# Transformer block: causal linear attention, softmax attention and four-expert feed-forward

A Trainium2 kernel in raw Bass, and a series of changes to it. Each change is traced through the code, then its result is given.

The kernel handles eight batches of 512 tokens by 128 channels, with five engine programs that synchronise through counted semaphores. `run` pipelines two batches: `front(b, ffn)` does normalisation and both attentions of batch b, and each `ffn(part)` call in it emits part of the expert layer of batch b - 1 through `back`. The tensor engine fills PSUM buffers `pp`, `ps`, `po` and `px`; the Activation and Vector engines read them into SBUF, Pool masks the diagonal blocks of `p2` and adds `x1` and `z` into `yout`, and the sync engine moves data. `wait(eng, s, b, n)` asks for `b * gains[s] + n`, plus a start value for `down_read`, so each semaphore with a gain must rise by that gain once per batch. Before a buffer is refilled, its writer waits for the count that its last reader raises.

## The inputs

The reference program's inputs, by name, type and shape:

~~~text
L0_attn_x: float32 [8, 512, 128]
L0_attn_Wq: float32 [128, 128]
L0_attn_Wk: float32 [128, 128]
L0_attn_Wv: float32 [128, 128]
L0_attn_Wo: float32 [128, 128]
L0_attn_gn_weight: float32 [128]
L0_attn_gn_bias: float32 [128]
L0_ffn_n1_w: float32 [128]
L0_ffn_n2_w: float32 [128]
L0_ffn_wq: float32 [128, 128]
L0_ffn_wk: float32 [128, 128]
L0_ffn_wv: float32 [128, 128]
L0_ffn_wo: float32 [128, 128]
L0_ffn_qn_w: float32 [8]
L0_ffn_kn_w: float32 [8]
L0_ffn_gate_w: float32 [4, 128]
L0_ffn_e0_up: float32 [256, 128]
L0_ffn_e0_down: float32 [128, 256]
L0_ffn_e1_w1: float32 [256, 128]
L0_ffn_e1_w2: float32 [256, 128]
L0_ffn_e1_down: float32 [128, 256]
L0_ffn_e2_l1: float32 [256, 128]
L0_ffn_e2_l2: float32 [256, 256]
L0_ffn_e2_l3: float32 [256, 256]
L0_ffn_e2_l4: float32 [128, 256]
L0_ffn_e3_down: float32 [128, 128]
L0_ffn_e3_up: float32 [256, 128]
L0_ffn_e3_out: float32 [128, 256]
~~~

## The kernel

This version passes the check below. Parts that the changes do not touch are left out, as marked.

~~~python
import numpy as np
from contextlib import ExitStack
import concourse.bass as bass
from concourse import mybir
B, T, C = 8, 512, 128
H, D = 16, 8
NT = T // 128
G, J = 4, 4
SW = 32
SHIFT = 3 * D
M0 = 32
CM = C - M0
E = 4
HID = 256
EPS_LN, EPS_RMS = 1e-5, 1.1920929e-07
NEG = -1e30
FMAX = float(np.finfo(np.float32).max)
RSQRT_SEED = 0x5F3759DF
P_QKV1 = 0
P_STK1 = 2
P_SC1 = 6
P_N1 = 14
P_QKV2 = 16
P_STK2 = 18
P_MAX = 22
MAX_UNITS = [(qt, kt, gp) for qt in range(NT) for kt in range(qt + 1) for gp in range(2)]
# ... lines 27 to 30 left out
P_UNITS = P_N2 + 2
# ... lines 32 to 34 left out
PARTS = 9
FRONT_STEPS, BACK_STEPS, N_CONSTS = 88, 28, 9
def tables():
# ... lines 38 to 53 left out
    return {
# ... lines 55 to 61 left out
        "t_first": np.tile((np.arange(E)[None, :] < np.arange(E)[:, None]).astype(f).reshape(1, E * E), (128, 1)),
    }
def build(nc, A):
    f32, f32r, bf16, i32 = mybir.dt.float32, mybir.dt.float32r, mybir.dt.bfloat16, mybir.dt.int32
    ALU, ACT, AX = mybir.AluOpType, mybir.ActivationFunctionType, mybir.AxisListType
    ctx = ExitStack()
    with ctx:
        def sb(name, shape, dt=f32):
            return ctx.enter_context(nc.sbuf_tensor(name, shape, dt))
        def pb(name, shape):
            return ctx.enter_context(nc.psum_tensor(name, shape, f32))
        def sem(name):
            return ctx.enter_context(nc.semaphore(name))
# ... lines 75 to 121 left out
        rcp = sb("rcp", [128, NT, H])
        xfT = sb("xfT", [128, T])
        gl = sb("gl", [128, 8, NT, E])
        mxm = sb("mxm", [128, NT, H])
        bsum = sb("bsum", [128, 3, NT])
        beats = sb("beats", [128, 3, NT, E, E])
        gsum = sb("gsum", [128, 4, NT])
        wts = sb("wts", [128, NT, E])
        hA = sb("hA", [128, 2, T])
        hB = sb("hB", [128, 2, T])
        h0 = sb("h0", [128, 2, T])
        h1 = sb("h1", [128, 2, T])
        h3a = sb("h3a", [128, T])
        h3 = sb("h3", [128, 2, T])
        sil = hB
        yout = sb("yout", [128, NT, C])
        pp = [pb(f"pair{i}", [128, 2, 512]) for i in range(2)]
        ps = pb("single", [128, 512])
        po = pb("outs", [128, 512])
        px = [pb(f"expert{i}", [128, 512]) for i in range(2)]
        waits_carried = {nc.vector: sem("waits_carried_dve"), nc.gpsimd: sem("waits_carried_pool")}
        gains = {}
        starts = {}
        def counted(name, gain):
            s = sem(name)
            gains[s] = gain
            return s
        loaded = sem("loaded")
        pool_made = sem("pool_made")
        consts_ready = sem("consts_ready")
        x_loaded = counted("x_loaded", 16)
        out_stored = counted("out_stored", 16)
        pair_filled = counted("pair_filled", P_UNITS)
        single_filled = counted("single_filled", S_UNITS)
        weighed = counted("weighed", NT + len(RUNS2))
        expert_filled = counted("expert_filled", X_UNITS)
        nat_ready = counted("nat_ready", 4)
        chT_ready = counted("chT_ready", 5)
        rotated = counted("rotated", 2)
        v_ready = counted("v_ready", 4)
        qk_ready = counted("qk_ready", 1)
        high_ready = counted("high_ready", 4)
# ... lines 164 to 183 left out
        mT_ready = counted("mT_ready", 1)
        exp_done = counted("exp_done", len(SC2_UNITS))
        diag_done = counted("diag_done", len(RUNS2))
        n2_read = counted("n2_read", 2)
        y_ready = counted("y_ready", 1)
        ysq_ready = counted("ysq_ready", 1)
        base_ready = counted("base_ready", 1)
        logits_read = counted("logits_read", 1)
        logits_ready = counted("logits_ready", 1)
        gexp_ready = counted("gexp_ready", 1)
        h_ready = counted("h_ready", 13)
        h1_ready = counted("h1_ready", 2)
        down_read = counted("down_read", NT)
        starts[down_read] = NT
        front_step = counted("front_step", FRONT_STEPS)
        back_step = counted("back_step", BACK_STEPS)
        def wait(eng, s, b, n):
            n += starts.get(s, 0)
            if not isinstance(b, int) or b * gains[s] + n > 0:
                eng.wait_ge(s, b * gains[s] + n)
        def apart(eng):
            eng.sem_inc(waits_carried[eng], 1)
        def heads(ap):
            return ap.rearrange("p t (h d) -> p (t h) d", d=D)
        def bc(ap, n):
            return ap.unsqueeze(len(ap.shape)).broadcast_to(list(ap.shape) + [n])
        pair_read = {}
        for m in range(2):
            pair_read[P_QKV1 + m] = [(v_ready, m + 1)]
            pair_read[P_N1 + m] = [(o1_copied, m + 1)]
            pair_read[P_QKV2 + m] = [(qkv2_read, m + 1)]
            pair_read[P_N2 + m] = [(n2_read, m + 1)]
            for layer, u in enumerate((P_STK1, P_STK2)):
                pair_read[u + 2 * m] = [(stack_a, 2 * layer + m + 1)]
                pair_read[u + 2 * m + 1] = [(stack_b, 2 * layer + m + 1)]
        for n in range(2 * NT):
            pair_read[P_SC1 + n] = [(p1_ready, n + 1)]
        for n in range(len(MAX_UNITS)):
            pair_read[P_MAX + n] = [(max_read, n + 1)]
        for n in range(len(SC2_UNITS)):
            pair_read[P_SC2 + n] = [(exp_done, n + 1)]
        single_read = {S_XN: (chT_ready, 1), S_QT: (qT_ready, 1), S_CROSS: (cross_ready, 1), S_ON: (chT_ready, 2),
                       S_WO1: (x1_ready, 1), S_H: (chT_ready, 3), S_MT: (mT_ready, 1), S_AO: (chT_ready, 4),
                       S_WO2: (y_ready, 1), S_XF: (chT_ready, 5)}
        for t in range(NT - 1):
            single_read[S_ST + t] = (state_read, t + 1)
        expert_read = {X_GATE: (logits_read, 1), X_D3: (h_ready, 3)}
        for m in range(2):
            for u, n in ((X_L1, 1), (X_L2, 4), (X_U3, 6), (X_L3, 8), (X_U0, 10)):
                expert_read[u + m] = (h_ready, n + m)
            expert_read[X_E1 + 2 * m] = (h_ready, 12 + m)
            expert_read[X_E1 + 2 * m + 1] = (h1_ready, m + 1)
        for t in range(NT):
            expert_read[X_DN + t] = (down_read, t + 1)
        def before(b, u, back, units):
            return (b, u - back) if u >= back else (b - 1, u - back + units)
        block = ctx.enter_context(nc.Block())
        def run(eng, front, back):
            front(0, lambda part: None)
            with eng.Fori(1, B) as b:
                front(b, lambda part: back(b - 1, part))
            for part in range(PARTS):
                back(B - 1, part)
        @block.tensor
        def _(pe):
            def pair(b, u):
                bb, prev = before(b, u, 2, P_UNITS)
                if not (isinstance(bb, int) and bb < 0):
                    for s, n in pair_read[prev]:
                        wait(pe, s, bb, n)
                return pp[u % 2]
            def single(b, u):
                bb, prev = before(b, u, 1, S_UNITS)
                if not (isinstance(bb, int) and bb < 0):
                    wait(pe, single_read[prev][0], bb, single_read[prev][1])
            def expert(b, u):
                bb, prev = before(b, u, 2, X_UNITS)
                wait(pe, expert_read[prev][0], bb, expert_read[prev][1])
                return px[u % 2]
            def channels_first(b, u):
                single(b, u)
                for t in range(NT):
                    last = nc.tensor.transpose(ps[:, t * 128:(t + 1) * 128], nat[:, t, :], ident[:])
                last.then_inc(single_filled, 1)
            def qkv(b, u, w):
                for m in range(2):
                    dst = pair(b, u + m)
                    for t in range(2 * m, 2 * m + 2):
                        last = nc.tensor.matmul(dst[:, t % 2, 0:3 * C], chT[:, t * 128:(t + 1) * 128], w[:],
                                                start=True, stop=True)
                    last.then_inc(pair_filled, 1)
            def stacks(b, u, layer):
                for s in range(2):
                    wait(pe, high_ready, b, 2 * layer + s + 1)
                    wait(pe, low_ready, b, 2 * layer + s + 1)
                    for gp in range(2):
                        dst = pair(b, u + 2 * s + gp)
                        for gg in range(2):
                            for t in range(NT):
                                src = stack[:, s, t, J * (2 * gp + gg):J * (2 * gp + gg) + J, :]
                                last = nc.tensor.transpose(dst[:, gg, t * 128:(t + 1) * 128],
                                                           src.rearrange("p j s -> p (j s)").bitcast(f32), ident[:])
                        last.then_inc(pair_filled, 1)
            def tokens_first(b, u, block_of):
                for m in range(2):
                    dst = pair(b, u + m)
                    for t in range(2 * m, 2 * m + 2):
                        for k in range(4):
                            last = nc.tensor.transpose(dst[:, t % 2, k * 128:(k + 1) * 128], block_of(t, k), ident[:])
                    last.then_inc(pair_filled, 1)
            def output(b, u, w, n):
                single(b, u)
                for t in range(NT):
                    last = nc.tensor.matmul(ps[:, t * n:(t + 1) * n], chT[:, t * 128:(t + 1) * 128], w[:],
                                            start=True, stop=True)
                last.then_inc(single_filled, 1)
            def front(b, ffn):
                wait(pe, nat_ready, b, 1)
# ... lines 302 to 308 left out
                for t in range(NT):
                    last = nc.tensor.transpose(ps[:, t * 128:(t + 1) * 128], qk[:, 0, t, :], ident[:])
                last.then_inc(single_filled, 1)
                wait(pe, v_ready, b, 2)
                for t in range(NT - 1):
                    single(b, S_ST + t)
                    nc.tensor.matmul(ps[:, 0:C], qk[:, 1, t, :], v1[:, t, :], start=True, stop=True)\
                        .then_inc(single_filled, 1)
                stacks(b, P_STK1, 0)
                single(b, S_CROSS)
                wait(pe, qT_ready, b, 1)
                wait(pe, state_ready, b, 2)
                for t in range(1, NT):
                    last = nc.tensor.matmul(ps[:, t * 128:(t + 1) * 128], state[:, t - 1, :],
                                            qT[:, t * 128:(t + 1) * 128], start=True, stop=True)
                last.then_inc(single_filled, 1)
                ffn(2)
                wait(pe, stack_a, b, 2)
                wait(pe, stack_b, b, 2)
                wait(pe, qx_ready, b, 4 * 16)
                def scores(t):
                    for gp in range(2):
                        dst = pair(b, P_SC1 + 2 * t + gp)
                        for gg in range(2):
                            g = 2 * gp + gg
                            last = nc.tensor.matmul(dst[:, gg, :], ks[:, g, t * 128:(t + 1) * 128],
                                                    qx[:, g, :, t * 128:(t + 1) * 128], start=True, stop=True)
                        last.then_inc(pair_filled, 1)
                def weigh_retained(t):
                    wait(pe, oT_ready, b, t)
                    wait(pe, p1_ready, b, 2 * t + 2)
                    for g in range(G):
                        last = nc.tensor.matmul(po[32 * g:32 * g + 32, :], v1[:, t, 32 * g:32 * g + 32],
                                                p1[:, t % 2, g, :, :], start=True, stop=True)
                    last.then_inc(weighed, 1)
# ... lines 344 to 359 left out
                wait(pe, chT_ready, b, 3)
                qkv(b, P_QKV2, w2)
                ffn(6)
                stacks(b, P_STK2, 1)
# ... lines 364 to 367 left out
                for n, (qt, kt, gp) in enumerate(MAX_UNITS):
                    dst = pair(b, P_MAX + n)
                    for gg in range(2):
                        g = 2 * gp + gg
# ... lines 372 to 378 left out
                for t in range(NT):
                    last = nc.tensor.transpose(ps[0:H, t * 128:(t + 1) * 128], mneg[:, t, :], ident[:])
                last.then_inc(single_filled, 1)
                ffn(8)
                wait(pe, qx_ready, b, 8 * 16)
                wait(pe, shift_ready, b, 4 * 16)
                wait(pe, v_ready, b, 4)
                def weigh(i):
                    g, kt = RUNS2[i]
                    if kt == 0:
                        wait(pe, oT_ready, b, 4 + g)
                    wait(pe, exp_done, b, max(n for n, u in enumerate(SC2_UNITS) if u[0] == i) + 1)
                    wait(pe, diag_done, b, i + 1)
                    for j in range(J):
                        last = nc.tensor.matmul(po[32 * j:32 * j + 32, kt * 128:T], v2[:, kt, (D + 1) * (J * g + j):(D + 1) * (J * g + j) + SW],
                                                p2[:, i % 2, j, kt * 128:T], start=kt == 0, stop=kt == NT - 1,
                                                skip_group_check=True)
                    last.then_inc(weighed, 1)
                for n, (i, qt, m) in enumerate(SC2_UNITS):
                    g, kt = RUNS2[i]
                    dst = pair(b, P_SC2 + n)
                    for q in range(m):
                        last = nc.tensor.matmul(dst[:, q, :], ks[:, g, kt * 128:(kt + 1) * 128],
                                                qx[:, g, :, (qt + q) * 128:(qt + q + 1) * 128], start=True, stop=True)
                    last.then_inc(pair_filled, 1)
                    if qt == kt and i > 0:
                        weigh(i - 1)
                weigh(len(RUNS2) - 1)
# ... lines 407 to 415 left out
                def up(u, w, src, blocks):
                    n = w.shape[-1] // blocks
                    for m in range(n // 128):
                        dst = expert(b, u + m)
                        for k in range(blocks):
                            last = nc.tensor.matmul(dst[:, :], w[:, k * n + m * 128:k * n + (m + 1) * 128],
                                                    src(k), start=k == 0, stop=k == blocks - 1)
                        last.then_inc(expert_filled, 1)
# ... lines 424 to 460 left out
            pe.wait_ge(loaded, 16 * len(ww))
            pe.wait_ge(consts_ready, N_CONSTS)
            run(pe, front, back)
        @block.scalar
        def _(act):
            A_ = nc.scalar.activation
            def pair(b, u):
                wait(act, pair_filled, b, u + 1)
                return pp[u % 2]
            def high_parts(b, layer):
                for s in range(2):
                    src = qk[:, s].rearrange("p t (h d) -> p (t h) d", d=D)
                    dst = stack[:, s].rearrange("p t h s -> p (t h) s")
                    step = (1, 2)[s]
                    dst = dst.rearrange("p a (r d) -> p a r d", d=D)[:, :, 0:step + 1:step, :]
                    A_(dst, src.unsqueeze(2).broadcast_to([128, NT * H, 2, D]), ACT.Copy).then_inc(high_ready, 1)
            def stacks(b, u):
                for s, dst in enumerate((qs, ks)):
                    src = pair(b, u + 2 * s)
                    A_(dst[:, 0:2, :], src[:, :, :], ACT.Copy).then_inc(stack_a, 1)
            def front(b, ffn):
                wait(act, single_filled, b, S_XN + 1)
                A_(chT[:, :], ps[:, :], ACT.Copy).then_inc(chT_ready, 1)
                ffn(0)
                ffn(1)
                for m in range(2):
                    wait(act, rotated, b, m + 1)
                    src = pp[(P_QKV1 + m) % 2]
                    A_(v1[:, 2 * m:2 * m + 2, :], src[:, :, 2 * C:3 * C], ACT.Copy).then_inc(v_ready, 1)
                wait(act, qk_ready, b, 1)
                high_parts(b, 0)
                wait(act, single_filled, b, S_QT + 1)
                wait(act, base_ready, b, 0)
                A_(qT[:, :], ps[:, :], ACT.Copy).then_inc(qT_ready, 1)
                stacks(b, P_STK1)
                wait(act, single_filled, b, S_CROSS + 1)
                A_(cross[:, 128:T], ps[:, 128:T], ACT.Copy).then_inc(cross_ready, 1)
                ffn(2)
                for m in range(2):
                    src = pair(b, P_N1 + m)
                    for t in range(2):
                        view = src[:, t, :].rearrange("p (j g k d) -> p j g k d", j=J, g=G, k=J)
                        for j in range(J):
                            i = A_(o1[:, 2 * m + t, :].rearrange("p (g j d) -> p g j d", g=G, j=J)[:, :, j, :],
                                   view[:, j, :, j, :], ACT.Copy)
                    i.then_inc(o1_copied, 1)
                ffn(3)
                wait(act, centred, b, 1)
                A_(sq[:, :, 0:C], o1[:, :, :], ACT.Square).then_inc(squared, 1)
                ffn(4)
                wait(act, single_filled, b, S_ON + 1)
                A_(chT[:, :], ps[:, :], ACT.Identity, scale=ww["w_gn"][:, 0:1], bias=ww["w_gn"][:, 1:2])\
                    .then_inc(chT_ready, 1)
                ffn(5)
                wait(act, single_filled, b, S_H + 1)
                A_(chT[:, :], ps[:, :], ACT.Copy, scale=ww["w_n12"][:, 0:1]).then_inc(chT_ready, 1)
                for m in range(2):
                    src = pair(b, P_QKV2 + m)
                    A_(sq[:, 2 * m:2 * m + 2, :], src[:, :, 0:2 * C], ACT.Square).then_inc(sq2_ready, 1)
                    A_(v2h[:, 2 * m:2 * m + 2, :, 0:D], src[:, :, 2 * C:3 * C].rearrange("p t (h d) -> p t h d", d=D),
                       ACT.Copy).then_inc(v_ready, 1)
                ffn(6)
                wait(act, qkv2_read, b, 2)
                high_parts(b, 1)
                stacks(b, P_STK2)
                ffn(7)
                wait(act, single_filled, b, S_MT + 1)
                A_(mT[:, :], ps[0:H, :], ACT.Copy).then_inc(mT_ready, 1)
                for n, (i, qt, m) in enumerate(SC2_UNITS):
                    src = pair(b, P_SC2 + n)
                    g, kt = RUNS2[i]
                    if qt == kt:
                        wait(act, weighed, b, NT + i - 1)
                    dst = p2[:, i % 2, :, qt * 128:(qt + m) * 128].rearrange("p j (q n) -> p q j n", n=128)
                    A_(dst, src[:, 0:m, :].rearrange("p q (j n) -> p q j n", j=J), ACT.Exp, scale=float(D) ** -0.5)\
                        .then_inc(exp_done, 1)
                wait(act, single_filled, b, S_AO + 1)
                A_(chT[:, :], ps[:, :], ACT.Copy).then_inc(chT_ready, 1)
                wait(act, y_ready, b, 1)
                for t in range(NT):
                    i = A_(sq[:, t, 0:C], z[:, t, :], ACT.Square, accum_out=gsum[:, 0, t:t + 1])
                i.then_inc(ysq_ready, 1)
                wait(act, single_filled, b, S_XF + 1)
                A_(xfT[:, :], ps[:, :], ACT.Copy, scale=ww["w_n12"][:, 1:2]).then_inc(chT_ready, 1)
            def back(b, part):
                def hidden(u, dst, func):
                    wait(act, expert_filled, b, u + 1)
                    A_(dst, px[u % 2][:, :], func).then_inc(h_ready, 1)
                if part == 0:
                    wait(act, logits_ready, b, 1)
                    A_(gl[:, 3], gl[:, 2], ACT.Exp).then_inc(gexp_ready, 1)
                if part == 1:
# ... lines 553 to 569 left out
                if part == 7:
                    hidden(X_E1 + 2, sil[:, 1, :], ACT.Silu)
            act.wait_ge(loaded, 16 * len(ww))
            act.wait_ge(consts_ready, N_CONSTS)
            run(act, front, back)
        @block.vector
        def _(dve):
            V = nc.vector
            done = {}
            def step(b, ins, s=front_step):
                ins.then_inc(s, 1)
                done[s] = done.get(s, 0) + 1
                wait(dve, s, b, done[s])
            def pair(b, u):
                wait(dve, pair_filled, b, u + 1)
                return pp[u % 2]
            def rsqrt(b, n):
                v, i, y, t = rs_v[:, 0:n], rs_i[:, 0:n], rs_y[:, 0:n], rs_t[:, 0:n]
                step(b, V.tensor_scalar(i, v.bitcast(i32), 1, None, ALU.logical_shift_right))
                step(b, V.tensor_scalar(y.bitcast(i32), i, -1, RSQRT_SEED, ALU.mult, ALU.add))
                for _ in range(3):
                    step(b, V.tensor_tensor(t, y, y, ALU.mult))
                    step(b, V.scalar_tensor_tensor(t, t, -0.5, v, ALU.mult, ALU.mult))
                    step(b, V.scalar_tensor_tensor(y, t, 1.5, y, ALU.add, ALU.mult))
            def moments(b, src):
                for t in range(NT):
                    i = V.bn_stats(stats[:, t, :], src[:, t, :])
                step(b, i)
                apart(dve)
                for t in range(NT):
                    i = V.bn_aggr(mv[:, t, :], stats[:, t, :])
                step(b, i)
                step(b, V.tensor_scalar(rs_v[:, 0:NT], mv[:, :, 1], EPS_LN, None, ALU.add))
                rsqrt(b, NT)
            def low_parts(b, layer):
                for s in range(2):
                    wait(dve, high_ready, b, 2 * layer + s + 1)
                    src = qk[:, s].rearrange("p t (h d) -> p (t h) d", d=D)
                    st = stack[:, s].rearrange("p t h s -> p (t h) s")
                    at = (2 * D, D)[s]
                    V.tensor_tensor(st[:, :, at:at + D], src, st[:, :, 0:D].bitcast(f32), ALU.subtract)\
                        .then_inc(low_ready, 1)
            def stacks(b, u):
                for s, dst in enumerate((qs, ks)):
                    src = pair(b, u + 2 * s + 1)
                    V.tensor_copy(dst[:, 2:4, :], src[:, :, :]).then_inc(stack_b, 1)
            def front(b, ffn):
                done[front_step] = 0
                wait(dve, x_loaded, b, 16)
                moments(b, x)
                wait(dve, single_filled, b, 0)
                for t in range(NT):
                    i = V.tensor_scalar(nat[:, t, :], x[:, t, :], mv[:, t, 0:1], rs_y[:, t:t + 1],
                                        ALU.subtract, ALU.mult)
                i.then_inc(nat_ready, 1)
                ffn(0)
                for m in range(2):
                    src = pair(b, P_QKV1 + m)[:, :, 0:2 * C]
                    tt = slice(2 * m, 2 * m + 2)
                    V.tensor_tensor(sq[:, tt, :], src, cos_t[:, tt, :], ALU.mult)
                    halves = lambda ap, k: ap.rearrange("p t (h d) -> p t h d", d=D)[:, :, :, 4 * k:4 * k + 4]
                    for k in range(2):
                        i = V.tensor_tensor(halves(rot[:, tt, :], k), halves(src, 1 - k), halves(sin_t[:, tt, :], k),
                                            ALU.mult)
                    i.then_inc(rotated, 1)
                wait(dve, rotated, b, 2)
                V.tensor_tensor(qk[:].rearrange("p s t c -> p t s c"), sq.rearrange("p t (s c) -> p t s c", s=2),
                                rot.rearrange("p t (s c) -> p t s c", s=2), ALU.add).then_inc(qk_ready, 1)
                wait(dve, qk_ready, b, 1)
                low_parts(b, 0)
                for t in range(NT - 1):
                    wait(dve, single_filled, b, S_ST + t + 1)
                    dst = state[:, 0, :] if t == 0 else state_in[:, :]
                    V.tensor_tensor(dst, ps[:, 0:C], ww["t_state"][:], ALU.mult).then_inc(state_read, 1)
# ... lines 644 to 650 left out
                def masked(t):
                    for gp in range(2):
                        src = pair(b, P_SC1 + 2 * t + gp)
                        if gp == 0:
                            wait(dve, weighed, b, t - 1)
                        dst = p1[:, t % 2, 2 * gp:2 * gp + 2].rearrange("p g j n -> p (g j) n")
                        V.tensor_tensor(dst, src[:].rearrange("p g (j n) -> p (g j) n", j=J),
                                        tri[:].unsqueeze(1).broadcast_to([128, 2 * J, 128]), ALU.mult)\
                            .then_inc(p1_ready, 1)
                def add_states(t):
                    wait(dve, weighed, b, t + 1)
                    V.tensor_tensor(oT[:, t, :].rearrange("p (j n) -> p j n", j=J),
                                    po[:].rearrange("p (j n) -> p j n", j=J),
                                    cross[:, t * 128:(t + 1) * 128].unsqueeze(1).broadcast_to([128, J, 128]),
                                    ALU.add).then_inc(oT_ready, 1)
# ... lines 666 to 683 left out
                ffn(4)
                wait(dve, single_filled, b, S_WO1 + 1)
                V.tensor_tensor(x1[:], x[:], ps[:].rearrange("p (t c) -> p t c", t=NT), ALU.add).then_inc(x1_ready, 1)
                wait(dve, x1_ready, b, 1)
# ... lines 688 to 692 left out
                step(b, V.tensor_scalar(rs_v[:, 0:NT], rs_t[:, 0:NT], EPS_RMS, None, ALU.add))
                rsqrt(b, NT)
                step(b, V.tensor_tensor(r12, r1, rs_y[:, 0:NT], ALU.mult))
                for t in range(NT):
                    i = V.tensor_scalar(nat[:, t, :], x1[:, t, :], mv[:, t, 0:1], r12[:, t:t + 1],
                                        ALU.subtract, ALU.mult)
                i.then_inc(nat_ready, 1)
                for t in range(NT):
                    i = V.tensor_scalar(z[:, t, :], x1[:, t, :], mv[:, t, 0:1], r1[:, t:t + 1],
                                        ALU.subtract, ALU.mult)
                step(b, i)
                ffn(5)
                wait(dve, sq2_ready, b, 2)
                step(b, V.tensor_reduce(rs_t[:, :], sq.rearrange("p t (h d) -> p (t h) d", d=D), AX.X, ALU.add))
                step(b, V.tensor_scalar(rs_v[:, :], rs_t[:, :], 1.0 / D, EPS_RMS, ALU.mult, ALU.add))
                rsqrt(b, 2 * NT * H)
                ry = rs_y[:].rearrange("p (t s h) -> p t s h", t=NT, s=2)
                step(b, V.tensor_tensor(rw.rearrange("p t (h d) -> p t h d", d=D), bc(ry[:, :, 0, :], D),
                                        wqk[:].unsqueeze(1).unsqueeze(1).broadcast_to([128, NT, H, D]), ALU.mult))
                for m in range(2):
                    wait(dve, v_ready, b, 2 + m + 1)
                    src = pp[(P_QKV2 + m) % 2]
                    tt = slice(2 * m, 2 * m + 2)
                    V.tensor_tensor(qk[:, 0, tt, :], src[:, :, 0:C], rw[:, tt, :], ALU.mult)
                    V.tensor_tensor(qk[:, 1, tt, :].rearrange("p t (h d) -> p t h d", d=D),
                                    src[:, :, C:2 * C].rearrange("p t (h d) -> p t h d", d=D),
                                    bc(ry[:, tt, 1, :], D), ALU.mult).then_inc(qkv2_read, 1)
                wait(dve, qkv2_read, b, 2)
                ffn(6)
                low_parts(b, 1)
                stacks(b, P_STK2)
                ffn(7)
                for n, (qt, kt, gp) in enumerate(MAX_UNITS):
                    src = pair(b, P_MAX + n)
                    V.tensor_reduce(mxp[:, qt, kt, 2 * J * gp:2 * J * (gp + 1)],
                                    src[:].rearrange("p g (j n) -> p (g j) n", j=J), AX.X, ALU.max).then_inc(max_read, 1)
                wait(dve, max_read, b, len(MAX_UNITS))
                for qt in range(NT):
                    i = V.tensor_reduce(mxm[:, qt, :], mxp[:, qt, 0:qt + 1, :].rearrange("p k h -> p h k"), AX.X, ALU.max)
                step(b, i)
                V.tensor_scalar(mneg[:].rearrange("p t (j g) -> p t g j", g=G),
                                mxm[:].rearrange("p t (g j) -> p t g j", j=J), -1.0, None, ALU.mult).then_inc(mneg_ready, 1)
# ... lines 735 to 738 left out
                for m in range(2):
                    src = pair(b, P_N2 + m)[:].rearrange("p t (h s) -> p (t h) s", s=SW)
                    tt = slice(2 * m, 2 * m + 2)
                    step(b, V.reciprocal(rcp[:, tt, :].rearrange("p t h -> p (t h)"), src[:, :, D]))
                    V.tensor_tensor(heads(nat[:, tt, :]), src[:, :, 0:D], bc(rcp[:, tt, :].rearrange("p t h -> p (t h)"), D),
                                    ALU.mult).then_inc(n2_read, 1)
                wait(dve, single_filled, b, S_WO2 + 1)
                V.tensor_tensor(z[:, :, M0:C], z[:, :, M0:C], ps[:, 0:NT * CM].rearrange("p (t c) -> p t c", t=NT),
                                ALU.add).then_inc(y_ready, 1)
# ... lines 748 to 754 left out
            def back(b, part):
                if part == 0:
# ... lines 757 to 784 left out
                    go(V.reciprocal(bsum[:, 2, :], bsum[:, 1, :]))
                    go(V.tensor_tensor(wts[:], gl[:, 6], bc(bsum[:, 2, :], E), ALU.mult))
                if part in (6, 7):
                    m = part - 6
                    wait(dve, expert_filled, b, X_E1 + 2 * m + 2)
                    wait(dve, h_ready, b, 12 + m)
                    V.tensor_tensor(h1[:, m, :], px[(X_E1 + 1) % 2][:], sil[:, m, :], ALU.mult).then_inc(h1_ready, 1)
                if part == 8:
                    wait(dve, base_ready, b, 1)
                    for t in range(NT):
                        wait(dve, expert_filled, b, X_DN + t + 1)
                        for e in range(E):
                            i = V.scalar_tensor_tensor(yout[:, t, M0:C], px[(X_DN + t) % 2][:, e * CM:(e + 1) * CM],
                                                       wts[:, t, e:e + 1], yout[:, t, M0:C], ALU.mult, ALU.add)
                            if e < E - 1:
                                step(b, i, back_step)
                            else:
                                i.then_inc(down_read, 1)
                    assert done[back_step] == BACK_STEPS, done
            dve.wait_ge(loaded, 16 * len(ww))
            V.tensor_copy(idb[:], ident[:]).then_inc(consts_ready, 1)
            V.tensor_copy(negb[:], neg32[:].unsqueeze(1).broadcast_to([128, J, 128])).then_inc(consts_ready, 1)
            V.tensor_tensor(wqk[:], ww["w_qk"][:, 0:D], ww["w_qk"][:, D:2 * D], ALU.mult).then_inc(consts_ready, 1)
            V.memset(v2[:], 0.0).then_inc(consts_ready, 1)
            dve.wait_ge(consts_ready, N_CONSTS - 1)
            V.memset(v2h[:, :, :, D:D + 1], 1.0).then_inc(consts_ready, 1)
            V.memset(wts[:], 0.0).then_inc(down_read, NT)
            dve.wait_ge(consts_ready, N_CONSTS)
            run(dve, front, back)
        @block.gpsimd
        def _(pool):
            Q = nc.gpsimd
            def front(b, ffn):
                for i, (g, kt) in enumerate(RUNS2):
                    wait(pool, exp_done, b, min(n for n, u in enumerate(SC2_UNITS) if u[0] == i) + 1)
                    apart(pool)
                    blk = p2[:, i % 2, :, kt * 128:(kt + 1) * 128]
                    Q.affine_select(out=blk, in_=blk, compare_op=ALU.is_ge, fill=0.0, base=0,
                                    pattern=[[0, J], [1, 128]], channel_multiplier=-1).then_inc(diag_done, 1)
                wait(pool, y_ready, b, 1)
                wait(pool, out_stored, b, 0)
                Q.tensor_tensor(yout[:], x1[:], z[:], ALU.add).then_inc(base_ready, 1)
            Q.memset(stack[:].bitcast(f32), 0.0).then_inc(pool_made, 1)
            pool.wait_ge(pool_made, 1)
            Q.memset(stack[:, 1, :, :, SHIFT:SHIFT + 1].bitcast(f32), 1.0).then_inc(consts_ready, 1)
            Q.memset(qx[:].bitcast(f32), 0.0).then_inc(consts_ready, 1)
            Q.memset(kx[:].bitcast(f32), 0.0).then_inc(consts_ready, 1)
            Q.memset(cross[:, 0:128], 0.0).then_inc(consts_ready, 1)
            run(pool, front, lambda b, part: None)
        @block.sync
        def _(sp):
            x_v = A["x"].rearrange("b (t p) c -> b p t c", p=128)
            out_v = A["out"].rearrange("b (t p) c -> b p t c", p=128)
            def expand(b, layer):
                wait(sp, stack_a, b, 2 * layer + 1)
                wait(sp, stack_b, b, 2 * layer + 1)
                for j in range(J):
                    sp.dma_start(qx[32 * j:32 * j + 32, :, j, :].bitcast(f32),
                                 qs[32 * j:32 * j + 32, :, :].bitcast(f32)).then_inc(qx_ready, 16)
            def store(b):
                wait(sp, down_read, b, NT)
                sp.dma_start(out_v[b], yout[:]).then_inc(out_stored, 16)
            def front(b, ffn):
                wait(sp, x1_ready, b, 0)
                sp.dma_start(x[:], x_v[b]).then_inc(x_loaded, 16)
                expand(b, 0)
                wait(sp, stack_a, b, 4)
                wait(sp, stack_b, b, 4)
                for j in range(J):
                    sp.dma_start(kx[32 * j:32 * j + 32, :, j, :].bitcast(f32),
                                 ks[32 * j:32 * j + 32, :, :].bitcast(f32)).then_inc(kx_ready, 16)
                expand(b, 1)
                wait(sp, mT_ready, b, 1)
                wait(sp, qx_ready, b, 8 * 16)
                for j in range(J):
                    sp.dma_start(qx[32 * j + SHIFT:32 * j + SHIFT + 1, :, j, :].bitcast(f32),
                                 mT[4 * j:4 * j + 4, :].bitcast(f32))\
                        .then_inc(shift_ready, 16)
                ffn(8)
            def back(b, part):
                if part == 8:
                    store(b)
            for name, dst in ww.items():
                sp.dma_start(dst[:], A[name]).then_inc(loaded, 16)
            run(sp, front, back)
            sp.wait_ge(out_stored, 16 * B)
def kernel(**inputs):
    import numpy as _np
# ... lines 873 to 875 left out
    I = {k: _np.asarray(v) for k, v in inputs.items()}
# ... lines 877 to 879 left out
    def blocks(m, n=None):
        m = m if n is None else m[:, n:]
        return m.reshape(-1, 128, m.shape[1]).transpose(1, 0, 2).reshape(128, -1)
# ... lines 883 to 902 left out
    for name, v in arrays.items():
        v = _np.ascontiguousarray(v)
        send[name + "_dram"] = v
        A[name] = nc.dram_tensor(name + "_dram", v.shape, _mybir.dt.from_np(v.dtype), kind="ExternalInput").ap()
    A["out"] = nc.dram_tensor("out_dram", (B, T, C), _mybir.dt.float32, kind="ExternalOutput").ap()
# ... lines 908 to 911 left out
~~~

## The check

Each version is built for the chip and then run in the instruction-level simulator with its race detector on. The run must end, and the outputs must be finite and agree with the reference within bounds. A version can fail by a data race (a PSUM bank conflict among them), a semaphore race, a deadlock, NaN or inf, wrong values, a read of memory that it has not written, or a refusal by the build. The simulator fills memory that was never written with NaN and refuses most reads of bytes that still belong to an earlier tile.

## Change 1, to the kernel above

~~~diff
--- before.py
+++ after.py
@@ -258,7 +258,8 @@
                     wait(pe, single_read[prev][0], bb, single_read[prev][1])
             def expert(b, u):
                 bb, prev = before(b, u, 2, X_UNITS)
-                wait(pe, expert_read[prev][0], bb, expert_read[prev][1])
+                if not (isinstance(bb, int) and bb < 0):
+                    wait(pe, expert_read[prev][0], bb, expert_read[prev][1])
                 return px[u % 2]
             def channels_first(b, u):
                 single(b, u)
@@ -595,7 +596,6 @@
                 for t in range(NT):
                     i = V.bn_stats(stats[:, t, :], src[:, t, :])
                 step(b, i)
-                apart(dve)
                 for t in range(NT):
                     i = V.bn_aggr(mv[:, t, :], stats[:, t, :])
                 step(b, i)
~~~

The change makes `expert` skip its wait when the preceding unit belongs to a batch with a negative integer index, and removes the `apart` call in `moments`. Two things are to be checked: whether every write to `px` still follows the last read of that buffer, first batch included, and whether `bn_aggr` reads `stats` only after every `bn_stats` has written it.

`expert` is reached through `back`, and `run` calls `back` in two ways. Inside `Fori` it passes `b - 1`, where b is the loop's index, the non-integer case that `wait` tests with `not isinstance(b, int)`. In the tail it passes `B - 1`, which is 7. `before` returns that batch or the one preceding it: an index expression in the loop, and 7 or 6 in the tail. Neither is a negative integer, so the guard is always true and the wait on `expert_read[prev]` is emitted as it was. In trip b = 1 an expression for batch -1 on `down_read` gives -4 + n + 4 = n, at most 4, which the memset of `wts` supplies. Every refill of `px[u % 2]` keeps its wait on unit u - 2.

`step(b, i)` attaches `front_step` to the fourth `bn_stats` and waits for its count. The first three come before that fourth Vector instruction on the same engine, so the wait for its count covers them too; the Trainium skill's page "VectorE: DVE Perf Modes" states that a semaphore removes the stale read. `apart` raised only `waits_carried`, so `stats` is complete without it.

Verdict: it passes the check.

Result: the version passed the check.

## Change 2, to the kernel above

~~~diff
--- before.py
+++ after.py
@@ -201,8 +201,6 @@
             n += starts.get(s, 0)
             if not isinstance(b, int) or b * gains[s] + n > 0:
                 eng.wait_ge(s, b * gains[s] + n)
-        def apart(eng):
-            eng.sem_inc(waits_carried[eng], 1)
         def heads(ap):
             return ap.rearrange("p t (h d) -> p (t h) d", d=D)
         def bc(ap, n):
@@ -595,7 +593,6 @@
                 for t in range(NT):
                     i = V.bn_stats(stats[:, t, :], src[:, t, :])
                 step(b, i)
-                apart(dve)
                 for t in range(NT):
                     i = V.bn_aggr(mv[:, t, :], stats[:, t, :])
                 step(b, i)
@@ -817,7 +814,6 @@
             def front(b, ffn):
                 for i, (g, kt) in enumerate(RUNS2):
                     wait(pool, exp_done, b, min(n for n, u in enumerate(SC2_UNITS) if u[0] == i) + 1)
-                    apart(pool)
                     blk = p2[:, i % 2, :, kt * 128:(kt + 1) * 128]
                     Q.affine_select(out=blk, in_=blk, compare_op=ALU.is_ge, fill=0.0, base=0,
                                     pattern=[[0, J], [1, 128]], channel_multiplier=-1).then_inc(diag_done, 1)
~~~

The change deletes `apart` and its two calls, and leaves the `waits_carried` semaphores allocated. Two things are to be checked: whether the `front_step` wait in `moments` alone holds `bn_aggr` until `stats` is complete, and whether the `exp_done` wait alone holds `affine_select` until the diagonal block of `p2` is written.

`moments` issues four `bn_stats`, one for each row of `stats`, and `step(b, i)` attaches `front_step` to the fourth. In the first call of a batch the wait is for `88 * b + 1`. Each earlier step was itself waited for, so that value is reached only when the fourth `bn_stats` completes. The other three come before the fourth on the same engine, so the wait for its count covers them too. By the Trainium skill's page "VectorE: DVE Perf Modes", a semaphore removes a stale same-engine read, so `stats` is complete. `apart` raised `waits_carried`, never `front_step`, and the 88 steps still add up.

Activation attaches `exp_done` to each `ACT.Exp` that writes `p2`. Pool waits for the first unit of run i, and with `apart` gone the instruction behind that wait is `affine_select` itself. Its block comes from Activation, not from a preceding Pool instruction. Slot `i % 2` is taken again only after `weighed` reaches `NT + i - 1`, which covers run i - 2, and `weigh` waits for `diag_done` at `i + 1`. The block is written before Pool touches it.

Verdict: it passes the check.

Result: the version passed the check.

## Change 3, to the kernel above

~~~diff
--- before.py
+++ after.py
@@ -617,7 +617,6 @@
                 done[front_step] = 0
                 wait(dve, x_loaded, b, 16)
                 moments(b, x)
-                wait(dve, single_filled, b, 0)
                 for t in range(NT):
                     i = V.tensor_scalar(nat[:, t, :], x[:, t, :], mv[:, t, 0:1], rs_y[:, t:t + 1],
                                         ALU.subtract, ALU.mult)
~~~

The change removes the Vector engine's wait on `single_filled` for the preceding batches, which stood before the first write to `nat` in `front`. Two things are to be checked: whether the tensor engine's last transposes from `nat` in one batch end before the next batch's write to `nat`, and whether each `nat_ready` count still stands for the rows its waiter reads.

The deleted line asked for `single_filled` at `b * S_UNITS`, meaning every `single` unit of the preceding batches. `channels_first` reads `nat[:, t, :]` by transposes into `ps`, and the batch's closing unit of this kind is `S_XF`, which Activation copies into `xfT`. In `front` the Vector engine's wait for `S_WO2 + 1` covers the tensor engine only as far as the matmuls of `S_WO2`; the `S_XF` transposes come after them.

In trip b = 1 the Vector engine then meets `x_loaded` at 32 and its own `front_step` counts. The load behind `x_loaded` waits for `x1_ready` at 1, which batch 0 gave long before `S_XF`, and `front_step` is raised by the Vector engine itself. So `nat` is rewritten from the new `x` while the transposes of batch 0 may still be reading it.

The `nat_ready` gain stays 4 and its increments are unchanged. But a count only says that rows were written; rows that batch 0's transposes rely on can already be replaced by batch 1's. The write to `nat` races with that read.

Verdict: it fails with a data race.

Result: the version failed with a data race.

~~~text
RaceCondition: Single-core race (core 0)
WRITE(nat) without proper synchronization with prior op READ(nat) which is PE instruction #335, but this WRITE is only synchronized with PE instructions through #334.
Prior Instruction I-542 :  PE Matmult wait:S[y_ready]>=1 out=[dt.float32@single_set:[[512, 128], [1, 128]]] in=[dt.float32@sb_t_id_set:[[128, 128], [1, 128]], dt.float32@nat_set:[[512, 128], [1, 128]]] start_tensor_calc=True stop_tensor_calc=True is_transpose=True tile_size=(128, 128) tile_position=(0, 0) 
[cut]
~~~

## Change 4, to the kernel above

~~~diff
--- before.py
+++ after.py
@@ -710,8 +710,7 @@
                 step(b, V.tensor_tensor(rw.rearrange("p t (h d) -> p t h d", d=D), bc(ry[:, :, 0, :], D),
                                         wqk[:].unsqueeze(1).unsqueeze(1).broadcast_to([128, NT, H, D]), ALU.mult))
                 for m in range(2):
-                    wait(dve, v_ready, b, 2 + m + 1)
-                    src = pp[(P_QKV2 + m) % 2]
+                    src = pair(b, P_QKV2 + m)
                     tt = slice(2 * m, 2 * m + 2)
                     V.tensor_tensor(qk[:, 0, tt, :], src[:, :, 0:C], rw[:, tt, :], ALU.mult)
                     V.tensor_tensor(qk[:, 1, tt, :].rearrange("p t (h d) -> p t h d", d=D),
@@ -808,7 +807,6 @@
             V.memset(v2[:], 0.0).then_inc(consts_ready, 1)
             dve.wait_ge(consts_ready, N_CONSTS - 1)
             V.memset(v2h[:, :, :, D:D + 1], 1.0).then_inc(consts_ready, 1)
-            V.memset(wts[:], 0.0).then_inc(down_read, NT)
             dve.wait_ge(consts_ready, N_CONSTS)
             run(dve, front, back)
         @block.gpsimd
~~~

The change makes the Vector engine wait on `pair_filled` through `pair` instead of on `v_ready` before the second layer's `qk` writes, and removes the memset of `wts` that increments `down_read`. Two things are to be checked: whether the two engines' accesses to each `P_QKV2` pair stay apart and precede its refill, and whether `down_read` can reach every awaited value given `starts`.

Both engines read each `P_QKV2` pair. Activation's order is Square into `sq`, copy into `v2h`, for m = 0 and then m = 1; the copies raise `v_ready`. The Vector engine formerly waited for copy m. `pair` now waits for `pair_filled`, 17 and 18 in batch 0, the same counts that release Activation. `wait(dve, sq2_ready, b, 2)` covers the second Square, but the second copy comes behind it. At m = 1 the buffer is `pp[17 % 2]`, so `pair1` can be read by the `v2h` copy and by the `qk` product together, on all 128 partitions. The Trainium skill's page "PSUM — Partial Sum Buffer" counts two reads of one bank and quadrant as a collision, even on disjoint columns.

A second fault lies in `down_read`: `starts` still adds 4 that nothing supplies. In trip b = 1 the tensor engine's first fills of `px` for batch 0 ask, through `expert` and batch -1, for `down_read` at -4 + n + 4 = n, and no addition can raise it before `px` is filled. Even past that, `store(0)` needs 8 and batch 0 gives at most 4. That deadlock arises only after the loop has begun, while the bank conflict already stands in `front(0)`.

Verdict: it fails with a data race.

Result: the version failed with a data race.

~~~text
PsumBankConflict: PSUM bank conflict (core 0): DVE READ(pair1) and the earlier Activation READ(pair1) both use PSUM bank 2, partitions 0-31, and nothing orders them: the earlier instruction is Activation instruction #32 and engine DVE is only synchronized with Activation instructions through #31. Two engines may not access one 2048-byte PSUM bank within the same 32-partition quadrant at the same time, reads included and whether or not their bytes overlap (here partitions 0-127 on Activation and 0-127 on DVE): the bank is one single-ported RAM per partition and the hardware does not arbitrate. On trn2 the NEFF runs to completion and NRT reports TRAINIUM_NC_ERROR_TYPE_PSUM_COLLISION (NRT_EXEC_COMPLETED_WITH_ERR, code 1004), a colliding read can return corrupted data and a colliding Activation or DVE write is mostly dropped; measured for every pairing of a PE write, an Activation read or write and a DVE read or write in one block, clean across quadrants and across banks. Order the two with a semaphore wait, or put them on different banks. (neuron-cc's scheduler fences such pairs, in a pass concourse does not run; Tile serializes the accesses to each PSUM bank.)
[cut]
~~~
